# Drain of the pipeline: the last tile's one-hot rows get buffers of their own, and its routing, gather and transposes move earlier in the turn

A Trainium2 kernel in raw Bass, reviewed for correctness before it was run.

## The reference

~~~python
import numpy as np
import jax
import jax.numpy as jnp
def _softmax(x, axis=-1):
    return jax.nn.softmax(x, axis=axis)
def _gelu(x):
    return jax.nn.gelu(x, approximate=True)
def _silu(x):
    return jax.nn.silu(x)
def _sigmoid(x):
    return jax.nn.sigmoid(x)
def _layernorm(x, axis=-1, eps=1e-05):
    m = jnp.mean(x, axis=axis, keepdims=True)
    v = jnp.var(x, axis=axis, keepdims=True)
    return (x - m) / jnp.sqrt(v + eps)
def _scatter_add(tgt, idx, src, axis=0):
    return tgt.at[idx].add(src)
def _segment_sum(src, seg, n):
    return jax.ops.segment_sum(src, seg, n)
kernel_name = 'mk_flamingo_gated_d1_seqx_r8_52c833'
def setup_inputs(seed: int=0):
    np.random.seed(seed)
    _w = jnp.asarray
    def _rec_inputs():
        import jax
        import jax.numpy as jnp
        _rk = jax.random.key(seed)
        x = 7.22e-05 + 1 * jax.random.normal(jax.random.fold_in(_rk, 1), (64, 64, 256), jnp.float32)
        _lenS = 64 - jax.random.randint(jax.random.fold_in(_rk, 7), (64,), 0, max(1, 64 // 4) + 1, jnp.int32)
        _lenS2 = 64 - jax.random.randint(jax.random.fold_in(_rk, 8), (64,), 0, max(1, 64 // 4) + 1, jnp.int32)
        _ctx_512P = jax.random.normal(jax.random.fold_in(_rk, 11), (64, 16, 64), jnp.float32)
        _ctx_512c = jax.random.dirichlet(jax.random.fold_in(_rk, 511), 0.3 * jnp.ones((16,), jnp.float32), (64, 64))
        _ctx_512t = jnp.einsum('bsk,bkd->bsd', _ctx_512c, _ctx_512P)
        _ctx_512t = _ctx_512t * jax.lax.rsqrt(jnp.mean(jnp.square(_ctx_512t)) + 1e-12) * 0.953939
        ctx_512 = -0.000514642 + 1.00011 * (_ctx_512t + 0.3 * jax.random.normal(jax.random.fold_in(_rk, 611), (64, 64, 64), jnp.float32))
        _g = jax.random.normal(jax.random.fold_in(_rk, 9001), (2, 1), jnp.float32)
        _g = jnp.sign(_g) * jnp.maximum(jnp.abs(_g), 1.0) + (_g == 0) * 1.0
        g_xattn = _g[0]
        g_ffn = _g[1]
        return (x, ctx_512, g_xattn, g_ffn)
    x, ctx_512, g_xattn, g_ffn = _rec_inputs()
    def _L0_xattn_setup():
        import jax, jax.numpy as jnp
        import numpy as np
        B, S, H, NH, L = (2, 256, 256, 16, 64)
        HD = H // NH
        key = jax.random.key(seed)
        k1, k2, k3, k4, k5 = jax.random.split(key, 5)
        scale = 0.02
        return {'q': jax.random.normal(k1, (B, S, H), dtype=jnp.float32), 'latent_kv': jax.random.normal(k2, (B, S, L), dtype=jnp.float32), 'Wq': jax.random.normal(k3, (H, H), dtype=jnp.float32) * scale, 'Wkv_expand': jax.random.normal(k4, (2 * H, L), dtype=jnp.float32) * scale, 'Wout': jax.random.normal(k5, (H, H), dtype=jnp.float32) * scale}
    _L0_xattn_all = _L0_xattn_setup()
    _L0_xattn_in = {k: v for k, v in _L0_xattn_all.items() if k in ('Wq', 'Wkv_expand', 'Wout')}
    del _L0_xattn_all
    def _L0_ffn_setup():
        import jax, jax.numpy as jnp
        import numpy as np
        from jax import lax
        D_MODEL = 256
        D_CROSS = 1024
        D_RETR = 128
        D_PRIV = 128
        N_EXPERTS = 2048
        N_HEADS = 8
        K_PER_HEAD = 8
        NUM_KEYS = int(np.sqrt(N_EXPERTS))
        BATCH, SEQ = (2, 256)
        key = jax.random.key(seed)
        ks = jax.random.split(key, 10)
        s = 0.02
        return {'hidden_states': jax.random.normal(ks[0], (BATCH, SEQ, D_MODEL), jnp.float32), 'W_up': jax.random.normal(ks[1], (D_CROSS, D_MODEL), jnp.float32) * s, 'b_up': jnp.zeros((D_CROSS,), jnp.float32), 'W_down': jax.random.normal(ks[2], (D_PRIV, D_CROSS), jnp.float32) * s, 'b_down': jnp.zeros((D_PRIV,), jnp.float32), 'W_q': jax.random.normal(ks[3], (D_RETR * N_HEADS, D_PRIV), jnp.float32) * s, 'keys': jax.random.normal(ks[4], (N_HEADS, NUM_KEYS, 2, D_RETR // 2), jnp.float32) * s, 'down_embed': jax.random.normal(ks[5], (N_EXPERTS, D_PRIV), jnp.float32) * s, 'up_embed': jax.random.normal(ks[6], (N_EXPERTS, D_MODEL), jnp.float32) * s}
    _L0_ffn_all = _L0_ffn_setup()
    _L0_ffn_in = {k: v for k, v in _L0_ffn_all.items() if k in ('W_up', 'b_up', 'W_down', 'b_down', 'W_q', 'keys', 'down_embed', 'up_embed')}
    del _L0_ffn_all
    return {'x': x, 'ctx_512': ctx_512, 'g_xattn': g_xattn, 'g_ffn': g_ffn, 'L0_xattn_Wq': _L0_xattn_in['Wq'], 'L0_xattn_Wkv_expand': _L0_xattn_in['Wkv_expand'], 'L0_xattn_Wout': _L0_xattn_in['Wout'], 'L0_ffn_W_up': _L0_ffn_in['W_up'], 'L0_ffn_b_up': _L0_ffn_in['b_up'], 'L0_ffn_W_down': _L0_ffn_in['W_down'], 'L0_ffn_b_down': _L0_ffn_in['b_down'], 'L0_ffn_W_q': _L0_ffn_in['W_q'], 'L0_ffn_keys': _L0_ffn_in['keys'], 'L0_ffn_down_embed': _L0_ffn_in['down_embed'], 'L0_ffn_up_embed': _L0_ffn_in['up_embed']}
def reference(x, ctx_512, g_xattn, g_ffn, L0_xattn_Wq, L0_xattn_Wkv_expand, L0_xattn_Wout, L0_ffn_W_up, L0_ffn_b_up, L0_ffn_W_down, L0_ffn_b_down, L0_ffn_W_q, L0_ffn_keys, L0_ffn_down_embed, L0_ffn_up_embed):
    import jax
    import jax.numpy as jnp
    def _L0_xattn_ref(q, latent_kv, Wq, Wkv_expand, Wout):
        import jax, jax.numpy as jnp
        import numpy as np
        B, S, H, NH, L = (2, 256, 256, 16, 64)
        HD = H // NH
        b, sq, _ = q.shape
        sk = latent_kv.shape[1]
        qp = q @ Wq.T
        kv = latent_kv @ Wkv_expand.T
        k, v = jnp.split(kv, 2, axis=-1)
        qh = qp.reshape(b, sq, NH, HD).transpose(0, 2, 1, 3)
        kh = k.reshape(b, sk, NH, HD).transpose(0, 2, 1, 3)
        vh = v.reshape(b, sk, NH, HD).transpose(0, 2, 1, 3)
        inv_sqrt_d = 1.0 / jnp.sqrt(jnp.float32(HD))
        scores = jnp.einsum('bhqd,bhkd->bhqk', qh, kh) * inv_sqrt_d
        causal = jnp.tril(jnp.ones((sq, sk), dtype=bool))
        scores = jnp.where(causal, scores, jnp.finfo(scores.dtype).min)
        attn = jax.nn.softmax(scores, axis=-1)
        out = jnp.einsum('bhqk,bhkd->bhqd', attn, vh)
        out = out.transpose(0, 2, 1, 3).reshape(b, sq, H)
        return out @ Wout.T
    def _L0_ffn_ref(hidden_states, W_up, b_up, W_down, b_down, W_q, keys, down_embed, up_embed):
        import jax, jax.numpy as jnp
        import numpy as np
        from jax import lax
        D_MODEL = 256
        D_CROSS = 1024
        D_RETR = 128
        D_PRIV = 128
        N_EXPERTS = 2048
        N_HEADS = 8
        K_PER_HEAD = 8
        NUM_KEYS = int(np.sqrt(N_EXPERTS))
        BATCH, SEQ = (2, 256)
        b, t, _ = hidden_states.shape
        act = jax.nn.silu
        h = act(jnp.einsum('btd,cd->btc', hidden_states, W_up) + b_up)
        h = jnp.einsum('btc,pc->btp', h, W_down) + b_down
        q = jnp.einsum('btp,rp->btr', h, W_q)
        q = q.reshape(b, t, 2, N_HEADS, D_RETR // 2).transpose(2, 0, 1, 3, 4)
        sim = jnp.einsum('pbthn,hkpn->pbthk', q, keys)
        scores, idx = lax.top_k(sim, K_PER_HEAD)
        sx, sy = (scores[0], scores[1])
        ix, iy = (idx[0], idx[1])
        all_scores = (sx[..., :, None] + sy[..., None, :]).reshape(b, t, N_HEADS, K_PER_HEAD * K_PER_HEAD)
        all_indices = (ix[..., :, None] * NUM_KEYS + iy[..., None, :]).reshape(b, t, N_HEADS, K_PER_HEAD * K_PER_HEAD)
        sc, pk = lax.top_k(all_scores, K_PER_HEAD)
        indices = jnp.take_along_axis(all_indices, pk, axis=-1)
        de = down_embed[indices]
        ue = up_embed[indices]
        z = jnp.einsum('btd,bthkd->bthk', h, de)
        z = act(z * jax.nn.softmax(sc, axis=-1))
        out = jnp.einsum('bthk,bthkd->btd', z, ue)
        return out
    x = x + jnp.tanh(g_xattn[0]) * _L0_xattn_ref(_layernorm(x, axis=-1), ctx_512, L0_xattn_Wq, L0_xattn_Wkv_expand, L0_xattn_Wout)
    x = x + jnp.tanh(g_ffn[0]) * _L0_ffn_ref(_layernorm(x, axis=-1), L0_ffn_W_up, L0_ffn_b_up, L0_ffn_W_down, L0_ffn_b_down, L0_ffn_W_q, L0_ffn_keys, L0_ffn_down_embed, L0_ffn_up_embed)
    return x
_drawn_inputs = setup_inputs
def setup_inputs(seed=0):
    import zlib
    import numpy as np
    out = dict(_drawn_inputs(seed))
    spreads = {'L0_ffn_b_up': (0.0, 0.8), 'L0_ffn_b_down': (0.0, 0.8)}
    factors = {'ctx_512': 2.803,
     'L0_xattn_Wq': 8.0,
     'L0_ffn_W_up': 8.0,
     'L0_ffn_W_down': 8.0,
     'L0_ffn_W_q': 8.0,
     'L0_ffn_keys': 8.0,
     'L0_ffn_down_embed': 8.0,
     'L0_ffn_up_embed': 8.0}
    for name, (base, spread) in spreads.items():
        noise = np.random.default_rng([zlib.crc32(name.encode()), seed]).standard_normal(out[name].shape)
        drawn = base * np.exp(spread * noise) if base else spread * noise
        out[name] = jnp.asarray(drawn.astype(out[name].dtype))
    for name, factor in factors.items():
        out[name] = (out[name] * factor).astype(out[name].dtype)
    return out
~~~

## The kernel before

This version passed the check below.

Parts that the change does not touch are left out, as marked.

~~~python
import concourse.bass as bass
from concourse import mybir
from contextlib import ExitStack
TOKENS, DM, CTX = 4096, 256, 64
SEQ, HEADS, HD = 64, 16, 16
DUP, DP = 1024, 128
RH, NK, K8 = 8, 45, 8
SLOTS = RH * K8
NE, R = 2048, 128
C = NE // R
TILE = 128
TILES = TOKENS // TILE
Q = TILE // 2
EPS = 1e-5
MASKED = -1e30
def flamingo_layer(nc, x, ctx_512, g_xattn, g_ffn, Wq, Wkv, Wout, W_up, b_up, W_down, b_down, W_r,
                   keys, down_embed, up_embed, out):
    F, H, U = mybir.dt.float32, mybir.dt.bfloat16, mybir.dt.uint32
    ALU, ACT, AX = mybir.AluOpType, mybir.ActivationFunctionType, mybir.AxisListType
    x_d = x.rearrange("b s d -> (b s) d").rearrange("(t p) d -> t p d", p=TILE)
    ctx_d = ctx_512.rearrange("b s d -> (b s) d").rearrange("(t p) d -> t p d", p=TILE)
    out_d = out.rearrange("b s d -> (b s) d").rearrange("(t p) d -> t p d", p=TILE)
    rows_d = nc.dram_tensor("expert_rows", (2, Q, 2, SLOTS), H, kind="Internal").ap()
    es = ExitStack()
    with es:
        def sb(name, shape, dt=F):
            return es.enter_context(nc.sbuf_tensor(name, shape, dt))
        def sem(name):
            return es.enter_context(nc.semaphore(name))
# ... lines 30 to 66 left out
        P = sb("P", [128, HEADS, SEQ])
        PT = sb("PT", [128, 8, TILE])
# ... lines 69 to 100 left out
        exr = sb("exr", [128, RH, 1])
        c_sm = sb("c_sm", [128, 2, Q, 2], H)
        p_sm = sb("p_sm", [128, 2, Q])
        hot_rT = sb("hot_rT", [R, Q, 2 * SLOTS], H)
        hot_r = sb("hot_r", [128, Q, R], H)
        hot_c = sb("hot_c", [128, Q, C], H)
        picked = sb("picked", [128, 2, 16, C])
        zs = sb("zs", [128, Q])
        zp = sb("zp", [128, Q])
        zt = sb("zt", [128, Q])
        u = sb("u", [128, Q])
        u_l = sb("u_l", [128, Q])
        u_ll = sb("u_ll", [128, Q])
        u_h = sb("u_h", [128, 3, Q, 2], H)
        uc = sb("uc", [128, 3, Q, 2 * C], H)
        coef = sb("coef", [R, C, 2, Q])
        up_pre_fill = coef[:, :, :, :].rearrange("r c h q -> r (c h q)")[:, 0:DUP].rearrange("p (a t) -> p a t", a=8)
        banks = [es.enter_context(nc.psum_tensor(f"bank{i}", [128, 512], F)) for i in range(8)]
        bT, bD, bG0, bG1, bS0, bS1, bP0, bP1 = banks
        bG, bS, bP = (bG0, bG1), (bS0, bS1), (bP0, bP1)
        gather_banks, late_gather_banks = (bG0, bG1, bG0, bG1), (bS0, bS1, bP0, bP1)
        wq_n = P[:, 0:8, :].rearrange("p h k -> p (h k)").rearrange("p (a k) -> p a k", a=2)
        wo_n = up_act[:, 0:4, :].rearrange("p a t -> p (a t)").rearrange("p (a k) -> p a k", a=2)
        wkv_n = PT[:, 0:4, :].rearrange("p a (b k) -> p a b k", b=2)
        z_flat = [z[:, n, :, :].rearrange("p t c -> p (t c)") for n in range(2)]
        zl_flat = [zl[:, n, :, :].rearrange("p t c -> p (t c)") for n in range(2)]
        wup_n = z_flat[0].rearrange("p (a k) -> p a k", a=8)
        wdn_n = z_flat[1][:, 0:DUP]
# ... lines 129 to 132 left out
        S = {n: sem(n) for n in (
# ... lines 134 to 145 left out
        class Tile:
# ... lines 147 to 160 left out
            def free(self, name, n=1):
                if self.t > 0:
                    self.eng.wait_ge(S[name], n * self.t)
            def free2(self, name):
                if self.t > 1:
                    self.eng.wait_ge(S[name], self.t - 1)
# ... lines 167 to 169 left out
        DEPTH = 5
# ... lines 171 to 202 left out
        WQ, WKV, WO, WUP, WDN, DE, KEYS = 0, 1, 2, range(3, 7), range(7, 9), range(9, 13), range(13, 15)
        BY_ACT = [WKV, *DE, *KEYS]
        def weights_bank(n):
            return bG[n % 2]
        def copy_weights(eng, n):
# ... lines 208 to 211 left out
            if n in BY_ACT:
                nc.scalar.activation(dst, src, ACT.Copy, scale=scale).then_inc(S["wT_act"], 1)
            elif scale == 1.0:
                nc.vector.tensor_copy(dst, src).then_inc(S["wT_dve"], 1)
            else:
                nc.vector.tensor_scalar(dst, src, scale, None, ALU.mult).then_inc(S["wT_dve"], 1)
        block = es.enter_context(nc.Block())
        @block.sync
        def _(sp):
            def turn(L, A, Fw, B, Ct, side):
                if L:
                    ls = 1 - side
                    L.free2("x1_ok")
                    sp.dma_start(xt[:, ls, :], x_d[L.t:L.t + 1, :, :].rearrange("a p d -> p (a d)")).then_inc(S[f"x_in{ls}"], 16)
                    L.free2("xT_pe")
                    sp.dma_start(ct[:, ls, :, :], ctx_d[L.t:L.t + 1, :, :].rearrange("a p d -> p a d").to_broadcast([128, 2, CTX])).then_inc(S[f"ctx_in{ls}"], 16)
                if B:
                    B.wait("rh_ok")
                    for half in range(2):
                        sp.dma_start(rows_d[side, :, half, :], r_h[half * Q:half * Q + Q, :]).then_inc(S["rows_out"], 16)
                    B.wait_dma("rows_out", 2)
                    B.free("g_pe3")
                    for part in range(2):
                        B.free(f"hotr_in{part}", 16)
                    for part in range(2):
                        qs = slice(part * Q // 2, (part + 1) * Q // 2)
                        sp.dma_start(hot_rT[:, qs, :].rearrange("r q s -> r (q s)"),
                                     rows_d[side:side + 1, qs, :, :].rearrange("b q h s -> b (q h s)").to_broadcast([128, Q * SLOTS]),
                                     ).then_inc(S[f"rows_in{part}"], 16)
                    B.free("w_pe3")
                    if B.last:
                        B.wait("g_pe3")
                    for part in range(2):
                        qs = slice(part * Q // 2, (part + 1) * Q // 2)
                        B.wait(f"hotrT{part}")
                        sp.dma_start_transpose(hot_r[:, qs, :], hot_rT[:, qs, :].rearrange("r q s -> r (q s)")).then_inc(S[f"hotr_in{part}"], 16)
                if Ct:
                    Ct.wait("y_ok")
                    sp.dma_start(out_d[Ct.t:Ct.t + 1, :, :].rearrange("a p d -> p (a d)"), x1k[:, 1 - side, :])\
                        .then_inc(S[f"y_out{1 - side}"], 16)
            sp.dma_start(wq_n, Wq.rearrange("(a p) k -> p a k", p=128)).then_inc(S["wq_in"], 16)
            start(sp, turn, 0)
            for rows in range(2):
                sp.dma_start(wkv_n[:, :, rows, :], Wkv.rearrange("(a p) k -> p a k", p=128)).then_inc(S["wkv_in"], 16)
            sp.dma_start(wo_n, Wout.rearrange("(a p) k -> p a k", p=128)).then_inc(S["wo_in"], 16)
            sp.dma_start(wup_n, W_up.rearrange("(a p) k -> p a k", p=128)).then_inc(S["wup_in"], 16)
            start(sp, turn, 1)
            sp.dma_start(gates[:, 0:1], g_xattn.rearrange("(a b) -> a b", b=1).to_broadcast([128, 1])).then_inc(S["small_in"], 16)
            sp.dma_start(gates[:, 1:2], g_ffn.rearrange("(a b) -> a b", b=1).to_broadcast([128, 1])).then_inc(S["small_in"], 16)
            sp.dma_start(bup_sb[:, :], b_up.rearrange("(a p) -> p a", p=128), allow_slow_non_contiguous=True).then_inc(S["small_in"], 16)
            sp.dma_start(bdn_sb[:, :], b_down.rearrange("(p a) -> p a", a=1)).then_inc(S["small_in"], 16)
            sp.dma_start(wdn_n, W_down).then_inc(S["wdn_in"], 16)
            sp.dma_start(de_n, down_embed.rearrange("(c r) d -> r c d", r=R)).then_inc(S["de_in"], 16)
            for s in range(2):
                sp.dma_start(wr_n[s * 64:s * 64 + 64, :, :],
                             W_r[s * 512:s * 512 + 512, :].rearrange("(h n) p -> n h p", n=64)).then_inc(S["router_in"], 16)
            sp.dma_start(keys_n[0:NK, :, :].rearrange("k h (s n) -> k h s n", s=2),
                         keys.rearrange("h k s n -> k h s n")).then_inc(S["router_in"], 16)
            sp.dma_start(ue[:, :, :], up_embed.rearrange("(c r) d -> r c d", r=R)).then_inc(S["ue_in"], 16)
            pipeline(sp, turn)
            for side in range(2):
                sp.wait_ge(S[f"y_out{side}"], 16 * (TILES // 2))
        @block.gpsimd
        def _(pool):
            def turn(L, A, Fw, B, Ct, side):
# ... lines 277 to 281 left out
                    nc.gpsimd.tensor_tensor(rstdb[:, :], vepsb[:, :], minus_half[:, :], ALU.pow).then_inc(S["lrstd_ok"], 1)
                if Fw:
                    Fw.wait("z_sb3")
                    Fw.free2("g_pe3")
                    Fw.wait("sums_ok")
                    if A:
                        A.wait("xn2_ok")
                    if L:
                        L.wait("xn_ok")
                    if Fw.last:
                        Fw.wait("rh_ok")
                    nc.gpsimd.tensor_tensor(zl[:, 1 - side, :, :], z[:, 1 - side, :, :], top_half(z[:, 1 - side, :, :]), ALU.subtract).then_inc(S["zl_ok"], 1)
                    Fw.wait("zl_ok")
                    nc.gpsimd.tensor_tensor(zll[:, 1 - side, :, :], zl[:, 1 - side, :, :], top_half(zl[:, 1 - side, :, :]), ALU.subtract).then_inc(S["zll_ok"], 1)
            steps = [0]
            def step(ins):
                ins.then_inc(S["const_step"], 1)
                steps[0] += 1
                pool.wait_ge(S["const_step"], steps[0])
            small = dict(allow_small_or_imprecise_dtypes=True)
            step(nc.gpsimd.memset(ident[:, :], 0.0))
            step(nc.gpsimd.memset(minus_half[:, :], -0.5))
            nc.gpsimd.affine_select(out=ident[:, :], in_=ident[:, :], compare_op=ALU.not_equal, fill=1.0,
                                    base=0, pattern=[[-1, 128]], channel_multiplier=1).then_inc(S["ident_ok"], 1)
            start(pool, turn, 0)
# ... lines 307 to 319 left out
            pool.wait_ge(S["ident_ok"], 1)
            nc.gpsimd.tensor_copy(ident_h[:, :], ident[:, :]).then_inc(S["consts"], 1)
            step(nc.gpsimd.memset(uc[:, :, :, :], 0.0))
            step(nc.gpsimd.iota(col_iota[:, :], pattern=[[1, C]], base=0, channel_multiplier=0, **small))
            step(nc.gpsimd.iota(a_iota[:, :, :], pattern=[[1, K8], [0, 2 * SLOTS]], base=0, channel_multiplier=0, **small))
            nc.gpsimd.iota(p_iota[:, :], pattern=[[0, 1]], base=0, channel_multiplier=1, **small).then_inc(S["consts"], 1)
            start(pool, turn, 1)
            pipeline(pool, turn)
        @block.scalar
        def _(act):
            def turn(L, A, Fw, B, Ct, side):
                def copy(dst, src, done, scale=1.0):
                    nc.scalar.activation(dst, src, ACT.Copy, scale=scale).then_inc(S[done], 1)
                def up_silu(n):
                    Fw.wait(f"up_pe{n}")
# ... lines 335 to 363 left out
                def similarities(s):
                    Fw.free2("top_i")
                    Fw.wait(f"sim_pe{s}")
                    copy(sims[:, 1 - side, RH * s:RH * s + RH, :], bP[s][:, 0:RH * NK].rearrange("t (h k) -> t h k", h=RH), f"sim_sb{s}")
                def exps(half):
                    A.wait(f"max{half}")
                    A.free("rinv_ok")
                    for n in range(8):
                        h = 8 * (n // 4) + 4 * half + n % 4
                        last = nc.scalar.activation(P[:, h, :], bS[half][:, SEQ * n:SEQ * n + SEQ], ACT.Exp, bias=smax[:, h:h + 1],
                                                    accum_out=rsum[:, h:h + 1])
                    last.then_inc(S[f"exp{half}"], 1)
                def probs_T(n):
                    A.wait(f"pt_pe{n}")
                    A.free("rT_pe")
                    copy(PT[:, :, :].rearrange("p (a g j) t -> p g a j t", a=2, g=2)[:, n, :, :, :], bP[n][:, :].rearrange("p (a j t) -> p a j t", a=2, j=2), f"pt_sb{n}")
                def coef_copy(k):
                    Ct.wait(f"w_pe{k}")
                    if k == 0:
                        Ct.free("out_pe")
                    copy(coef[:, :, :, 16 * k:16 * k + 16], (bS if Ct.last else bG)[k % 2][:, :].rearrange("r (q h c) -> r c h q", q=16, h=2), f"w_sb{k}")
                def z_copy(n):
                    if n == 0:
                        Fw.free2("g_pe3")
                        Fw.free2("zll_ok")
                    Fw.wait(f"z_pe{n}")
                    copy(z[:, 1 - side, :, 4 * n:4 * n + 4], bS[n % 2][:, :].rearrange("r (c t) -> r t c", c=4), f"z_sb{n}")
                def repeat_top(T):
                    T.wait("top_i")
                    T.free("pick_ok")
                    copy(top_rep[:, :, :, :], topi[:, :, :].rearrange("p l a -> p a l").unsqueeze(3).to_broadcast([128, K8, 2 * RH, K8]), "rep_ok")
                def expert_exp(T):
                    T.wait("dif_ok")
                    T.free("p_ok")
                    nc.scalar.activation(ex[:, :, :], dif[:, :, :], ACT.Exp).then_inc(S["ex_ok"], 1)
                if A:
                    A.wait("xT_pe")
                    A.free("q_pe")
                    copy(xnT[:, :, :], bT[:, 0:256].rearrange("p (a t) -> p a t", a=2), "xT_sb")
                    A.wait("xT_pe")
                    A.free("v_pe")
                    copy(ctxT[:, :, :, :], bT[:, 256:384].rearrange("l (b k) -> l b k", b=2)
                         .unsqueeze(2).to_broadcast([2 * CTX, 2, 2, SEQ]), "ctxT_sb")
                if B and Ct and not B.last:
                    repeat_top(B)
# ... lines 409 to 437 left out
                if A and not Fw:
                    act.wait_ge(S["small_in"], 64)
                    nc.scalar.activation(gates[:, :], gates[:, :], ACT.Tanh).then_inc(S["gate_done"], 1)
                    act.wait_ge(S["gate_done"], 1)
                    nc.scalar.activation(gates[:, 1:2], gates[:, 1:2], ACT.Copy, scale=0.5).then_inc(S["gate_done"], 1)
                if A:
                    exps(0)
# ... lines 445 to 454 left out
                if Fw:
                    Fw.wait("hid_pe")
                    Fw.free("z_pe3")
                    nc.scalar.activation(hT[:, :], bD[:, 0:TILE], ACT.Identity, bias=bdn_sb[:, 0:1],
                                         scale=1.0 if Ct else 0.5).then_inc(S["hid_sb"], 1)
                if A:
                    probs_T(0)
                    probs_T(1)
                    A.wait("rinv_ok")
                    A.free("rT_pe")
                    copy(r_wide[:, :, :], rinv[:, :].unsqueeze(2).to_broadcast([128, HEADS, HD]), "rw_ok")
                if Fw and Fw.t == 0:
                    for n in KEYS:
# ... lines 468 to 471 left out
                if A:
                    A.wait("rT_pe")
                    A.free("o_ok")
                    copy(rT[:, :, :], bD[:, 256:512].rearrange("d (a q) -> d a q", a=2), "rT_sb")
                if A and not Fw:
                    for n in DE:
                        copy_weights(act, n)
                if Fw:
                    similarities(0)
                    similarities(1)
                    z_copy(2)
                if Ct:
                    coef_copy(0)
                    coef_copy(1)
                    coef_copy(2)
                if Ct:
                    coef_copy(3)
                if Fw:
                    z_copy(3)
                if B:
                    B.wait("sm_pe")
                    B.free2("hotc")
                    for half in range(2):
                        rows, cols = slice(half * 64, half * 64 + 64), slice(half * Q, half * Q + Q)
                        src = bT[rows, 256:512].rearrange("p (n t) -> p n t", n=2)
                        nc.scalar.activation(c_sm[rows, side, :, :], src[:, 0, cols].unsqueeze(2).to_broadcast([64, Q, 2]), ACT.Copy)
                        last = nc.scalar.activation(p_sm[rows, side, :], src[:, 1, cols], ACT.Copy)
                    last.then_inc(S["sm_ok"], 1)
                if Fw and Fw.last:
                    repeat_top(Fw)
                    expert_exp(Fw)
                if A:
                    A.wait("x2T_pe")
                    A.free("up_pe1")
                    copy(xn2T[:, :, :], bG1[:, 0:256].rearrange("p (a t) -> p a t", a=2), "x2T_sb")
            start(act, turn, 0)
            copy_weights(act, WKV)
# ... lines 509 to 511 left out
        def _(dve):
            def turn(L, A, Fw, B, Ct, side):
                cs = 1 - side
                def gathered(k):
                    Ct.wait(f"g_pe{k}")
                    Ct.wait("hotc")
                    if k < 2:
                        Ct.free(f"zs{k + 2}")
                    else:
                        Ct.wait(f"zs{k - 2}")
                    for half in range(2):
                        rows = slice(64 * half, 64 * half + 64)
                        last = nc.vector.tensor_tensor(picked[rows, k % 2, :, :],
                                                       (late_gather_banks if Ct.late else gather_banks)[k][rows, :].rearrange("s (q h c) -> s q h c", q=16, h=2)[:, :, half, :],
                                                       hot_c[rows, 16 * k:16 * k + 16, :], ALU.mult)
                    last.then_inc(S[f"gm{k}"], 1)
                def gathered_sum(k):
                    Ct.wait(f"gm{k}")
                    nc.vector.tensor_reduce(zs[:, 16 * k:16 * k + 16], picked[:, k % 2, :, :], AX.X, ALU.add).then_inc(S[f"zs{k}"], 1)
                def hot_T(part):
                    qs = slice(part * Q // 2, (part + 1) * Q // 2)
                    B.wait_dma(f"rows_in{part}")
                    nc.vector.tensor_scalar(hot_rT[:, qs, :], hot_rT[:, qs, :], p_iota[:, 0:1], None, ALU.is_equal).then_inc(S[f"hotrT{part}"], 1)
                def coef_parts(n):
                    Ct.wait(f"uh{n + 1}")
                    Ct.free("w_pe3")
                    for half in range(2):
                        rows = slice(64 * half, 64 * half + 64)
                        last = nc.vector.tensor_tensor(uc[rows, n, :, C * half:C * half + C].rearrange("s q (c b) -> s q c b", b=2),
                                                       hot_c[rows, :, :].rearrange("s q (c b) -> s q c b", b=2),
                                                       u_h[rows, n, :, :].unsqueeze(2).to_broadcast([64, Q, C // 2, 2]), ALU.mult)
                    last.then_inc(S[f"uc{n}"], 1)
                def scores_max(half):
                    A.wait("s_pe")
                    nc.vector.reduce_max(smax[:, :].rearrange("p (a g h) -> p g a h", a=2, g=2)[:, half, :, :],
                                         bS[half][:, :].rearrange("p (a h k) -> p a h k", a=2, h=4), AX.X,
                                         negate=True).then_inc(S[f"max{half}"], 1)
                def up_silu(n):
                    Fw.wait(f"tanh{n}")
                    nc.vector.scalar_tensor_tensor(up_act[:, 4 * n:4 * n + 4, :], up_t[:, 4 * n:4 * n + 4, :], 1.0,
                                                   up_pre_fill[:, 4 * n:4 * n + 4, :], ALU.add, ALU.mult).then_inc(S[f"act{n}"], 1)
                def best_keys():
# ... lines 554 to 558 left out
                    nc.vector.tensor_tensor(sums[:, :, :, :],
                                            top[:, 0:RH, :].unsqueeze(3).to_broadcast([128, RH, K8, K8]),
                                            top[:, RH:2 * RH, :].unsqueeze(2).to_broadcast([128, RH, K8, K8]), ALU.add).then_inc(S["sums_ok"], 1)
                def gates_of_slots():
                    B.wait("ex_ok")
                    nc.vector.reduce_sum(exs[:, :, 0], ex[:, :, :], AX.X).then_inc(S["exs_ok"], 1)
# ... lines 565 to 567 left out
                    B.free("sm_pe")
                    nc.vector.tensor_copy(sm_in[:, 0, :, :], rc_i[:, 1:2, :].to_broadcast([128, 2, SLOTS])).then_inc(S["rdup_ok"], 1)
                    B.wait("exr_ok")
                    B.free("sm_pe")
                    for half in range(2):
                        last = nc.vector.tensor_tensor(sm_in[:, 1, half, :].rearrange("p (h k) -> p h k", h=RH), ex[:, :, :],
                                                       exr[:, :, :].to_broadcast([128, RH, K8]), ALU.mult)
                    last.then_inc(S["p_ok"], 1)
                def searches():
                    Fw.wait("sums_ok")
# ... lines 578 to 593 left out
                def decode(T):
# ... lines 595 to 606 left out
                    nc.vector.tensor_tensor(eq[:, :, :], ab_h[:, :].unsqueeze(1).to_broadcast([128, K8, 2 * SLOTS]),
                                            a_iota[:, :, :], ALU.is_equal).then_inc(S["eq_ok"], 1)
                    T.wait("eq_ok")
                    T.wait("rep_ok")
# ... lines 611 to 625 left out
                    T.free("rows_out", 32)
                    nc.vector.tensor_copy(r_h[:, :], rc_i[:, 0, :]).then_inc(S["rh_ok"], 1)
                if Ct:
                    Ct.wait("sm_ok")
                    nc.vector.tensor_tensor(
                        hot_c[:, :, :].rearrange("s q (c b) -> s q c b", b=2),
                        c_sm[:, cs, :, :].unsqueeze(2).to_broadcast([128, Q, C // 2, 2]),
                        col_iota[:, :].rearrange("s (c b) -> s c b", b=2).unsqueeze(1).to_broadcast([128, Q, C // 2, 2]), ALU.is_equal).then_inc(S["hotc"], 1)
                if B and Ct and not B.last:
                    decode(B)
# ... lines 636 to 652 left out
                if Ct:
# ... lines 654 to 659 left out
                    Ct.wait("zs3")
                    nc.vector.tensor_tensor(zp[:, :], zs[:, :], p_sm[:, cs, :], ALU.mult).then_inc(S["zp_ok"], 1)
                if A and not Fw:
                    for n in (WO, *WUP):
# ... lines 664 to 673 left out
                if Ct:
                    Ct.wait("u_ok")
                    nc.vector.tensor_copy(u_h[:, 0, :, :], u[:, :].unsqueeze(2).to_broadcast([128, Q, 2])).then_inc(S["uh1"], 1)
                    Ct.wait("uh1")
                    nc.vector.tensor_tensor(u_l[:, :], u[:, :], u_h[:, 0, :, 0], ALU.subtract).then_inc(S["ul_ok"], 1)
                    Ct.wait("ul_ok")
                    nc.vector.tensor_copy(u_h[:, 1, :, :], u_l[:, :].unsqueeze(2).to_broadcast([128, Q, 2])).then_inc(S["uh2"], 1)
                if Ct:
                    Ct.wait("uh2")
                    nc.vector.tensor_tensor(u_h[:, 2, :, :], u_l[:, :].unsqueeze(2).to_broadcast([128, Q, 2]), u_h[:, 1, :, :], ALU.subtract).then_inc(S["uh3"], 1)
                    coef_parts(0)
                    coef_parts(1)
                    coef_parts(2)
                if A:
                    A.wait("rT_sb")
                    A.free("wo_pe")
                    nc.vector.tensor_tensor(oT[:, :, :], bD[:, 0:256].rearrange("d (a q) -> d a q", a=2), rT[:, :, :], ALU.mult).then_inc(S["o_ok"], 1)
                if A and not Fw:
                    copy_weights(dve, WDN[1])
                if Fw and Fw.t == 0:
                    dve.wait_ge(S["simw_pe"], 1)
                    for s in range(2):
                        last = nc.vector.tensor_copy(simW[:, s, :], bG[s][:, 0:RH * NK])
                    last.then_inc(S["simw_done"], 1)
                if Fw and Ct:
                    best_keys()
                if B:
                    gates_of_slots()
                if L:
                    L.wait_dma_side(f"x_in{1 - side}")
                    nc.vector.bn_stats(st6[:, :], xt[:, 1 - side, :]).then_inc(S["stats"], 1)
                if L:
                    L.wait("stats")
                    nc.vector.bn_aggr(mv[:, :], st6[:, :]).then_inc(S["stats2"], 1)
                if L:
                    L.wait("stats2")
                    nc.vector.tensor_scalar(veps[:, :], mv[:, 1:2], EPS, None, ALU.add).then_inc(S["eps_ok"], 1)
                if B and Ct:
                    hot_T(0)
                    hot_T(1)
                if A:
                    A.wait("wo_pe")
                    A.free2("x1k_ok")
                    if not Fw:
                        dve.wait_ge(S["gate_done"], 2)
                    nc.vector.scalar_tensor_tensor(x1[:, side, :], bD[:, 0:DM], gates[:, 0:1], xt[:, side, :],
                                                   ALU.mult, ALU.add).then_inc(S["x1_ok"], 1)
# ... lines 721 to 723 left out
                if A:
                    A.wait("lstats")
                    nc.vector.bn_aggr(mvb[:, :], st6b[:, :]).then_inc(S["lstats2"], 1)
                    A.wait("lstats2")
                    nc.vector.tensor_scalar(vepsb[:, :], mvb[:, 1:2], EPS, None, ALU.add).then_inc(S["leps_ok"], 1)
                if L:
                    L.wait("rstd_ok")
# ... lines 731 to 756 left out
        def _(pe):
# ... lines 758 to 776 left out
            def turn(L, A, Fw, B, Ct, side):
                cs = 1 - side
                def gather(T, zs, k):
                    bank = (late_gather_banks if T.late else gather_banks)[k]
                    if k % 2 == 0:
                        T.wait(f"hotrT{k // 2}")
                    if k == 0:
                        T.wait("zll_ok")
                        if not T.late:
                            T.free("y_ok")
                    if T.last:
                        T.free(f"gm{k}")
                    elif T.late:
                        pe.wait_ge(S[("z_sb2", "z_sb3", "sim_sb0", "sim_sb1")[k]], TILES)
                    elif k >= 2:
                        T.wait(f"gm{k - 2}")
                    parts = [zz[:, zs, :, :].bitcast(H)[:, :, 1::2] for zz in (z, zl)] + [zll[:, zs, :, :]]
                    for q in range(16 * k, 16 * k + 16):
                        for n, part in enumerate(parts):
                            last = mm(bank[:, 32 * (q - 16 * k):32 * (q - 16 * k) + 32], hot_rT[:, q, :],
                                      part.rearrange("r (h q) c -> r h q c", h=2)[:, :, q, :], start=(n == 0), stop=(n == 2))
                    last.then_inc(S[f"g_pe{k}"], 1)
                def scatter(k):
                    if k == 0:
                        for n in range(3):
                            Ct.wait(f"uc{n}")
                    Ct.wait_dma(f"hotr_in{k // 2}")
                    bank = (bS if Ct.last else bG)[k % 2]
                    if k >= 2:
                        Ct.wait(f"w_sb{k - 2}")
                    elif Ct.last:
                        Ct.wait(f"gm{k}")
                    elif not Ct.late:
                        Ct.wait(f"gm{k + 2}")
                    elif k == 0:
                        Ct.free("y_ok")
                    for q in range(16 * k, 16 * k + 16):
                        for n in range(3):
                            last = mm(bank[:, 32 * (q - 16 * k):32 * (q - 16 * k) + 32], hot_r[:, q, :], uc[:, n, q, :],
                                      start=(n == 0), stop=(n == 2))
                    last.then_inc(S[f"w_pe{k}"], 1)
                def up(n):
                    Fw.wait("x2T_sb")
                    Fw.free(f"z_sb{2 + n}")
                    if Fw.t == 0:
                        pe.wait_ge(S["wT_dve"], 6)
                    bank = bS[n] if Ct else bG[n]
                    for m in range(4):
                        c = 4 * n + m
                        for k in range(2):
                            last = mm(bank[:, 128 * m:128 * m + 128], WupT[:, k, 128 * c:128 * c + 128], xn2T[:, k, :],
                                      start=(k == 0), stop=(k == 1))
                    last.then_inc(S[f"up_pe{n}"], 1)
                def scores():
# ... lines 831 to 842 left out
                    for half in range(2):
                        for g in range(2):
                            rows = slice(64 * g, 64 * g + 64)
                            for s in range(2):
                                last = mm(bS[g][64 * s:64 * s + 64, 256 * half:256 * half + 256], qT[rows, half, 64 * s:64 * s + 64],
                                          k_diag[rows, half, s, :, :].rearrange("p h k -> p (h k)"), start=False, stop=half == 1)
                    last.then_inc(S["s_pe"], 1)
                def dense(n):
# ... lines 851 to 855 left out
                    for m in range(4):
                        c = 4 * n + m
                        last = mm(bS[n % 2][:, 128 * m:128 * m + 128], deT[:, R * c:R * c + R], hT[:, :], start=True, stop=True)
                    last.then_inc(S[f"z_pe{n}"], 1)
                def similarity(s):
                    Fw.wait("hid_sb")
                    Fw.free(f"sim_sb{s}")
                    if A:
                        A.wait(f"pt_sb{s}")
                    mm(bP[s][:, 0:RH * NK], hT[:, :], simW[:, s, :], start=True, stop=True).then_inc(S[f"sim_pe{s}"], 1)
                def probs_T(n):
                    A.wait(f"exp{n}")
                    if n == 0:
                        A.wait("v_sb0")
                        A.wait("v_sb1")
                    if Fw:
                        Fw.free(f"sim_sb{n}")
                    for j in range(4):
                        hp = 4 * (j // 2) + 2 * n + j % 2
                        last = nc.tensor.transpose(bP[n][:, 128 * j:128 * j + 128],
                                                   P[:, 2 * hp:2 * hp + 2, :].rearrange("p h k -> p (h k)"), ident[:, :])
                    last.then_inc(S[f"pt_pe{n}"], 1)
                def inputs_T(T, ctx_side):
                    T.wait("xn_ok")
                    T.wait_dma_side(f"ctx_in{ctx_side}")
                    if B:
                        B.wait("sm_ok")
                    for k in range(2):
                        nc.tensor.transpose(bT[:, 128 * k:128 * k + 128], xn1[:, 128 * k:128 * k + 128], ident[:, :])
                    nc.tensor.transpose(bT[:, 256:384], ct[:, ctx_side, :, :].rearrange("p b d -> p (b d)"), ident[:, :]).then_inc(S["xT_pe"], 1)
                def normed_T():
                    A.wait("xn2_ok")
# ... lines 888 to 970 left out
                if A:
# ... lines 972 to 983 left out
                    for a in range(2):
                        last = mm(bD[:, 256 + 128 * a:384 + 128 * a], r_wide[:, 8 * a:8 * a + 8, :].rearrange("q h d -> q (h d)"), ident[:, :],
                                  start=True, stop=True)
                    last.then_inc(S["rT_pe"], 1)
# ... lines 988 to 992 left out
                    dense(2)
                    pe.wait_ge(S["simw_done"], 1)
                if Fw:
                    similarity(0)
                    similarity(1)
                if Fw and not Ct and Fw.t > 0:
                    output()
                if Fw and Fw.t > 0:
                    dense(2)
                if Ct:
                    scatter(0)
                    scatter(1)
                    scatter(2)
                if Ct:
                    scatter(3)
                if A and (Ct or not Fw):
                    output()
                if A and not Fw:
                    for n in DE:
                        transpose_weights(n)
                if Fw:
                    dense(3)
                if B:
                    B.wait("rdup_ok")
                    B.wait("p_ok")
                    for n in range(2):
                        last = nc.tensor.transpose(bT[:, 256 + 128 * n:384 + 128 * n], sm_in[:, n, :, :].rearrange("p a s -> p (a s)"), ident[:, :])
                    last.then_inc(S["sm_pe"], 1)
                if B and B.last:
                    for k in range(4):
                        gather(B, side, k)
                if Ct:
                    Ct.wait("w_sb3")
                    if Ct.last:
                        Ct.free("y_ok")
                    if Ct.t == 0:
                        pe.wait_ge(S["ue_in"], 16)
                    for c in range(C):
                        if c == 3 * C // 4:
                            if A:
                                normed_T()
                            if L:
                                inputs_T(L, 1 - side)
                        last = mm(bG0[:, 0:DM], coef[:, c, :, :].rearrange("r h q -> r (h q)"), ue[:, c, :], start=(c == 0), stop=(c == C - 1))
                    last.then_inc(S["out_pe"], 1)
                if not Ct:
# ... lines 1039 to 1046 left out
_INS = ["x", "ctx_512", "g_xattn", "g_ffn", "L0_xattn_Wq", "L0_xattn_Wkv_expand", "L0_xattn_Wout", "L0_ffn_W_up",
        "L0_ffn_b_up", "L0_ffn_W_down", "L0_ffn_b_down", "L0_ffn_W_q", "L0_ffn_keys", "L0_ffn_down_embed",
        "L0_ffn_up_embed"]
def kernel(**inputs):
# ... lines 1051 to 1056 left out
    for name in _INS:
        a = _np.ascontiguousarray(inputs[name])
        arrays[f"in_{name}"] = a
        args.append(nc.dram_tensor(f"in_{name}", a.shape, _mybir.dt.from_np(a.dtype), kind="ExternalInput").ap())
    args.append(nc.dram_tensor("out", (64, 64, 256), _mybir.dt.float32, kind="ExternalOutput").ap())
# ... lines 1062 to 1065 left out
~~~

## The change

In the drain, the last tile's expert one-hots no longer wait for `hot_rT` and `hot_r` to come free. They are built in `WupT` and `deT`, which are dead after the last `dense(3)`, and transposed into side 0 of `z` and `zl`, which is dead after the previous tile's gather. With that dependency gone, slot softmax, `hot_T`, `slots_T` and `gather` of the last tile run ahead of the previous tile's `scatter`. This shortens the serial tail of the kernel.

~~~diff
--- before.py
+++ after.py
@@ -114,8 +114,13 @@
         u_h = sb("u_h", [128, 3, Q, 2], H)
         uc = sb("uc", [128, 3, Q, 2 * C], H)
         coef = sb("coef", [R, C, 2, Q])
         up_pre_fill = coef[:, :, :, :].rearrange("r c h q -> r (c h q)")[:, 0:DUP].rearrange("p (a t) -> p a t", a=8)
+        hot_rT_parts = [hot_rT[:, p * Q // 2:(p + 1) * Q // 2, :] for p in range(2)]
+        hot_r_parts = [hot_r[:, p * Q // 2:(p + 1) * Q // 2, :] for p in range(2)]
+        last_rT_parts = [b.bitcast(H).rearrange("r (q s) -> r q s", q=Q // 2)
+                         for b in (WupT[:, :, :].rearrange("p k n -> p (k n)"), deT[:, :])]
+        last_r_parts = [b[:, 0, :, :].rearrange("r t c -> r (t c)").bitcast(H).rearrange("s (q r) -> s q r", q=Q // 2) for b in (z, zl)]
         banks = [es.enter_context(nc.psum_tensor(f"bank{i}", [128, 512], F)) for i in range(8)]
         bT, bD, bG0, bG1, bS0, bS1, bP0, bP1 = banks
         bG, bS, bP = (bG0, bG1), (bS0, bS1), (bP0, bP1)
         gather_banks, late_gather_banks = (bG0, bG1, bG0, bG1), (bS0, bS1, bP0, bP1)
@@ -229,23 +234,24 @@
                     B.wait("rh_ok")
                     for half in range(2):
                         sp.dma_start(rows_d[side, :, half, :], r_h[half * Q:half * Q + Q, :]).then_inc(S["rows_out"], 16)
                     B.wait_dma("rows_out", 2)
-                    B.free("g_pe3")
-                    for part in range(2):
-                        B.free(f"hotr_in{part}", 16)
+                    if B.last:
+                        B.wait("z_pe3")
+                    else:
+                        B.free("g_pe3")
+                        for part in range(2):
+                            B.free(f"hotr_in{part}", 16)
+                    rT, rows = (last_rT_parts, last_r_parts) if B.last else (hot_rT_parts, hot_r_parts)
                     for part in range(2):
                         qs = slice(part * Q // 2, (part + 1) * Q // 2)
-                        sp.dma_start(hot_rT[:, qs, :].rearrange("r q s -> r (q s)"),
+                        sp.dma_start(rT[part].rearrange("r q s -> r (q s)"),
                                      rows_d[side:side + 1, qs, :, :].rearrange("b q h s -> b (q h s)").to_broadcast([128, Q * SLOTS]),
                                      ).then_inc(S[f"rows_in{part}"], 16)
-                    B.free("w_pe3")
-                    if B.last:
-                        B.wait("g_pe3")
+                    B.free("g_pe3" if B.last else "w_pe3")
                     for part in range(2):
-                        qs = slice(part * Q // 2, (part + 1) * Q // 2)
                         B.wait(f"hotrT{part}")
-                        sp.dma_start_transpose(hot_r[:, qs, :], hot_rT[:, qs, :].rearrange("r q s -> r (q s)")).then_inc(S[f"hotr_in{part}"], 16)
+                        sp.dma_start_transpose(rows[part], rT[part].rearrange("r q s -> r (q s)")).then_inc(S[f"hotr_in{part}"], 16)
                 if Ct:
                     Ct.wait("y_ok")
                     sp.dma_start(out_d[Ct.t:Ct.t + 1, :, :].rearrange("a p d -> p (a d)"), x1k[:, 1 - side, :])\
                         .then_inc(S[f"y_out{1 - side}"], 16)
@@ -287,10 +293,8 @@
                     if A:
                         A.wait("xn2_ok")
                     if L:
                         L.wait("xn_ok")
-                    if Fw.last:
-                        Fw.wait("rh_ok")
                     nc.gpsimd.tensor_tensor(zl[:, 1 - side, :, :], z[:, 1 - side, :, :], top_half(z[:, 1 - side, :, :]), ALU.subtract).then_inc(S["zl_ok"], 1)
                     Fw.wait("zl_ok")
                     nc.gpsimd.tensor_tensor(zll[:, 1 - side, :, :], zl[:, 1 - side, :, :], top_half(zl[:, 1 - side, :, :]), ALU.subtract).then_inc(S["zll_ok"], 1)
             steps = [0]
@@ -387,8 +391,17 @@
                         Fw.free2("g_pe3")
                         Fw.free2("zll_ok")
                     Fw.wait(f"z_pe{n}")
                     copy(z[:, 1 - side, :, 4 * n:4 * n + 4], bS[n % 2][:, :].rearrange("r (c t) -> r t c", c=4), f"z_sb{n}")
+                def slots_sm():
+                    B.wait("sm_pe")
+                    B.free2("hotc")
+                    for half in range(2):
+                        rows, cols = slice(half * 64, half * 64 + 64), slice(half * Q, half * Q + Q)
+                        src = bT[rows, 256:512].rearrange("p (n t) -> p n t", n=2)
+                        nc.scalar.activation(c_sm[rows, side, :, :], src[:, 0, cols].unsqueeze(2).to_broadcast([64, Q, 2]), ACT.Copy)
+                        last = nc.scalar.activation(p_sm[rows, side, :], src[:, 1, cols], ACT.Copy)
+                    last.then_inc(S["sm_ok"], 1)
                 def repeat_top(T):
                     T.wait("top_i")
                     T.free("pick_ok")
                     copy(top_rep[:, :, :, :], topi[:, :, :].rearrange("p l a -> p a l").unsqueeze(3).to_broadcast([128, K8, 2 * RH, K8]), "rep_ok")
@@ -479,25 +492,20 @@
                 if Fw:
                     similarities(0)
                     similarities(1)
                     z_copy(2)
+                if B and B.last:
+                    slots_sm()
                 if Ct:
                     coef_copy(0)
                     coef_copy(1)
                     coef_copy(2)
                 if Ct:
                     coef_copy(3)
                 if Fw:
                     z_copy(3)
-                if B:
-                    B.wait("sm_pe")
-                    B.free2("hotc")
-                    for half in range(2):
-                        rows, cols = slice(half * 64, half * 64 + 64), slice(half * Q, half * Q + Q)
-                        src = bT[rows, 256:512].rearrange("p (n t) -> p n t", n=2)
-                        nc.scalar.activation(c_sm[rows, side, :, :], src[:, 0, cols].unsqueeze(2).to_broadcast([64, Q, 2]), ACT.Copy)
-                        last = nc.scalar.activation(p_sm[rows, side, :], src[:, 1, cols], ACT.Copy)
-                    last.then_inc(S["sm_ok"], 1)
+                if B and not B.last:
+                    slots_sm()
                 if Fw and Fw.last:
                     repeat_top(Fw)
                     expert_exp(Fw)
                 if A:
@@ -528,11 +536,11 @@
                 def gathered_sum(k):
                     Ct.wait(f"gm{k}")
                     nc.vector.tensor_reduce(zs[:, 16 * k:16 * k + 16], picked[:, k % 2, :, :], AX.X, ALU.add).then_inc(S[f"zs{k}"], 1)
                 def hot_T(part):
-                    qs = slice(part * Q // 2, (part + 1) * Q // 2)
+                    rT = (last_rT_parts if B.last else hot_rT_parts)[part]
                     B.wait_dma(f"rows_in{part}")
-                    nc.vector.tensor_scalar(hot_rT[:, qs, :], hot_rT[:, qs, :], p_iota[:, 0:1], None, ALU.is_equal).then_inc(S[f"hotrT{part}"], 1)
+                    nc.vector.tensor_scalar(rT, rT, p_iota[:, 0:1], None, ALU.is_equal).then_inc(S[f"hotrT{part}"], 1)
                 def coef_parts(n):
                     Ct.wait(f"uh{n + 1}")
                     Ct.free("w_pe3")
                     for half in range(2):
@@ -680,8 +688,12 @@
                     nc.vector.tensor_copy(u_h[:, 1, :, :], u_l[:, :].unsqueeze(2).to_broadcast([128, Q, 2])).then_inc(S["uh2"], 1)
                 if Ct:
                     Ct.wait("uh2")
                     nc.vector.tensor_tensor(u_h[:, 2, :, :], u_l[:, :].unsqueeze(2).to_broadcast([128, Q, 2]), u_h[:, 1, :, :], ALU.subtract).then_inc(S["uh3"], 1)
+                    if B and B.last:
+                        gates_of_slots()
+                        hot_T(0)
+                        hot_T(1)
                     coef_parts(0)
                     coef_parts(1)
                     coef_parts(2)
                 if A:
@@ -696,9 +708,9 @@
                         last = nc.vector.tensor_copy(simW[:, s, :], bG[s][:, 0:RH * NK])
                     last.then_inc(S["simw_done"], 1)
                 if Fw and Ct:
                     best_keys()
-                if B:
+                if B and not B.last:
                     gates_of_slots()
                 if L:
                     L.wait_dma_side(f"x_in{1 - side}")
                     nc.vector.bn_stats(st6[:, :], xt[:, 1 - side, :]).then_inc(S["stats"], 1)
@@ -707,9 +719,9 @@
                     nc.vector.bn_aggr(mv[:, :], st6[:, :]).then_inc(S["stats2"], 1)
                 if L:
                     L.wait("stats2")
                     nc.vector.tensor_scalar(veps[:, :], mv[:, 1:2], EPS, None, ALU.add).then_inc(S["eps_ok"], 1)
-                if B and Ct:
+                if B and Ct and not B.last:
                     hot_T(0)
                     hot_T(1)
                 if A:
                     A.wait("wo_pe")
@@ -792,9 +804,9 @@
                         T.wait(f"gm{k - 2}")
                     parts = [zz[:, zs, :, :].bitcast(H)[:, :, 1::2] for zz in (z, zl)] + [zll[:, zs, :, :]]
                     for q in range(16 * k, 16 * k + 16):
                         for n, part in enumerate(parts):
-                            last = mm(bank[:, 32 * (q - 16 * k):32 * (q - 16 * k) + 32], hot_rT[:, q, :],
+                            last = mm(bank[:, 32 * (q - 16 * k):32 * (q - 16 * k) + 32], (last_rT_parts if T.last else hot_rT_parts)[k // 2][:, q % (Q // 2), :],
                                       part.rearrange("r (h q) c -> r h q c", h=2)[:, :, q, :], start=(n == 0), stop=(n == 2))
                     last.then_inc(S[f"g_pe{k}"], 1)
                 def scatter(k):
                     if k == 0:
@@ -811,9 +823,9 @@
                     elif k == 0:
                         Ct.free("y_ok")
                     for q in range(16 * k, 16 * k + 16):
                         for n in range(3):
-                            last = mm(bank[:, 32 * (q - 16 * k):32 * (q - 16 * k) + 32], hot_r[:, q, :], uc[:, n, q, :],
+                            last = mm(bank[:, 32 * (q - 16 * k):32 * (q - 16 * k) + 32], (last_r_parts if Ct.last else hot_r_parts)[k // 2][:, q % (Q // 2), :], uc[:, n, q, :],
                                       start=(n == 0), stop=(n == 2))
                     last.then_inc(S[f"w_pe{k}"], 1)
                 def up(n):
                     Fw.wait("x2T_sb")
@@ -862,8 +874,14 @@
                     Fw.free(f"sim_sb{s}")
                     if A:
                         A.wait(f"pt_sb{s}")
                     mm(bP[s][:, 0:RH * NK], hT[:, :], simW[:, s, :], start=True, stop=True).then_inc(S[f"sim_pe{s}"], 1)
+                def slots_T():
+                    B.wait("rdup_ok")
+                    B.wait("p_ok")
+                    for n in range(2):
+                        last = nc.tensor.transpose(bT[:, 256 + 128 * n:384 + 128 * n], sm_in[:, n, :, :].rearrange("p a s -> p (a s)"), ident[:, :])
+                    last.then_inc(S["sm_pe"], 1)
                 def probs_T(n):
                     A.wait(f"exp{n}")
                     if n == 0:
                         A.wait("v_sb0")
@@ -998,8 +1016,12 @@
                 if Fw and not Ct and Fw.t > 0:
                     output()
                 if Fw and Fw.t > 0:
                     dense(2)
+                if B and B.last:
+                    slots_T()
+                    for k in range(4):
+                        gather(B, side, k)
                 if Ct:
                     scatter(0)
                     scatter(1)
                     scatter(2)
@@ -1011,17 +1033,10 @@
                     for n in DE:
                         transpose_weights(n)
                 if Fw:
                     dense(3)
-                if B:
-                    B.wait("rdup_ok")
-                    B.wait("p_ok")
-                    for n in range(2):
-                        last = nc.tensor.transpose(bT[:, 256 + 128 * n:384 + 128 * n], sm_in[:, n, :, :].rearrange("p a s -> p (a s)"), ident[:, :])
-                    last.then_inc(S["sm_pe"], 1)
-                if B and B.last:
-                    for k in range(4):
-                        gather(B, side, k)
+                if B and not B.last:
+                    slots_T()
                 if Ct:
                     Ct.wait("w_sb3")
                     if Ct.last:
                         Ct.free("y_ok")
~~~

## The check

The check is the build for the chip, then a run in the instruction-level simulator with its race detector on. The run must end, and the outputs must be finite and agree with the reference within bounds. The ways it can end:

A. it passes
B. a data race: two accesses to the same memory (SBUF, PSUM or DRAM) that nothing orders, a PSUM bank conflict among them
C. a semaphore race: a wait that different increments can meet, or an increment or clear that is not ordered with a wait and can change what the wait sees
D. deadlock or hang: instructions wait on each other for ever, whether the build finds the cycle, the simulator stops, or the run times out
E. NaN or inf turns up in an output or on the way
F. wrong values: finite, but they differ from the reference by more than the check allows
G. a read of memory that was never written or still holds another tile's data, or an access out of bounds
H. the build refuses the kernel: no space, an operand or instruction that the hardware rules do not allow, or a check of the builder such as low-precision accumulation
I. the chip stops the program with an error

## The review, before the run

The sides give the stages: with A = t, the others are L = t+1, Fw = t-1, B = t-2, Ct = t-3. The only turn whose schedule changes much has B = 31, Ct = 30 and A, Fw, L empty.

**`WupT` and `deT` as `last_rT_parts`.** The last readers are `up` and `dense(3)` of tile 31, one turn earlier. SP takes `B.wait("z_pe3")` before the row DMA, and `up` precedes it through the hidden-layer chain. Each region must hold 32*128 = 4096 bf16, which is 2048 fp32. The index pair `[k // 2][:, q % (Q // 2), :]` is right for q = 16k..16k+15. Safe.

**`z[:, 0]` and `zl[:, 0]` as `last_r_parts`.** Each is 128*16 fp32 = 4096 bf16. The last reader is `gather` of tile 30. SP waits `B.free("g_pe3" if B.last else "w_pe3")`, so `g_pe3` >= 31. This needs even tiles on side 0; the code that sets `side` is not shown. The chosen wait is consistent with that.

**PSUM.** `gather(31, k)` writes `bS0, bS1, bP0, bP1` after `T.free(f"gm{k}")`, i.e. after DVE has read tile 30's products. `scatter(30)` uses `bG`. `slots_T(31)` overwrites `bT[:, 256:512]` after `rdup_ok` and `p_ok`. DVE raises those after waiting on `sm_ok` of tile 30 for `hotc`. Safe.

**Deadlock.**
- DVE `gates_of_slots` needs `ex_ok`, raised by ACT in the turn before.
- `hot_T` needs `rows_in`, which needs only `rh_ok`, `rows_out` and `z_pe3`.
- PE `gather(31)` needs `hotrT` and `zll_ok`.
- ACT `slots_sm` needs `sm_pe`, issued before `scatter(30)`.

No cycle appears. Dropping Pool's `rh_ok` wait removes no visible data dependency.

**`rows_in{part}`.** Before tile 31's load, SP has already waited `hotrT{part}` of tile 30, which follows DVE's wait on tile 30's load. The increments stay ordered.

**`hotr_in{part}`.** This is the doubtful place. Every earlier tile had two guards:
- `B.free(f"hotr_in{part}", 16)` let SP see the previous transpose complete.
- `B.free("w_pe3")` held the new transpose until the previous tile's scatter had passed its own wait.

For B = 31 both are gone. They were removed because the data buffers differ, but the semaphore is still the same one.

With numbers: tile 30's part-0 transpose takes `hotr_in0` from 480 to 496. PE's `scatter(0)` of tile 30 waits `Ct.wait_dma(f"hotr_in{k // 2}")`, i.e. >= 496. Tile 31's part-0 transpose adds 16 more to the same semaphore. SP issues it after `rh_ok`, `rows_out`, `z_pe3`, `g_pe3` >= 31 and `hotrT0` of tile 31.

None of those waits on `hotr_in0`, the semaphore of tile 30's transpose. On PE, `gather(31)` now comes before `scatter(30)`, so the first shown wait for tile 30's transpose comes after everything that releases tile 31's transpose. If both were in flight, 496 could be made of, say, 8 + 8 increments. `scatter(30)` would then read `hot_r` before it has fully landed.

The Trainium skill's page "DMA: Bandwidth & Descriptors" says that DMAs on one issuing engine do not complete in FIFO order. It also says that two in flight on one semaphore let a wait pass early, and it asks for one semaphore per in-flight slot. The kernel follows this elsewhere with `rows_in{part}`, `hotr_in{part}` and `x_in{ls}`. In simulated time tile 30's transposes probably finish long before, so the values would be right; a detector that reasons by order should still object if nothing orders the two.

**Numerics.** The arithmetic is the same, and bf16 one-hots of 0 and 1 are exact.

Least trusted: the `hotr_in0`/`hotr_in1` increments of tile 31 against PE's waits for tile 30.

Chances: A 29%, B 9%, C 53%, D 2%, E 1%, F 2%, G 1%, H 2%, I 1%.

Forecast: C

## The result

The version failed with a data race.

~~~text
RaceCondition: Single-core race (core 0)
WRITE(hot_c) without proper synchronization with prior op READ(hot_c) which is DVE instruction #3442, but this WRITE is only synchronized with DVE instructions through #3435.
Prior Instruction I-10770 : DVE TensorTensor wait:S[w_pe3]>=30 out=[dt.bfloat16@uc_set+4096:[[6144, 64], [32, 64], [1, 16]]] in=[dt.bfloat16@hot_c_set:[[1024, 64], [1, 1024]], dt.bfloat16@u_h_set+256:[[384, 64], [2, 64], [0, 8], [1, 2]]] op=AluOpType.mult 
Current Instruction I-10773 : DVE TensorTensor wait:S[sm_ok]>=32 out=[dt.bfloat16@hot_c_set:[[1024, 128], [1, 1024]]] in=[dt.bfloat16@c_sm_set+128:[[256, 128], [2, 64], [0, 8], [1, 2]], dt.bfloat16@col_iota_set:[[16, 128], [0, 64], [1, 16]]] op=AluOpType.is_equal  update:S[hotc]++1
~~~

## The repair

A later version passed the same check. Against the failing version:

~~~diff
--- before.py
+++ after.py
@@ -629,18 +629,20 @@
                     T.wait("e_ok")
                     nc.vector.tensor_scalar(rc_i[:, 0, :], e_i[:, :], R - 1, None, ALU.bitwise_and)
                     nc.vector.tensor_scalar(rc_i[:, 1, :], e_i[:, :], R.bit_length() - 1, None,
                                             ALU.logical_shift_right).then_inc(S["rci_ok"], 1)
                     T.wait("rci_ok")
                     T.free("rows_out", 32)
                     nc.vector.tensor_copy(r_h[:, :], rc_i[:, 0, :]).then_inc(S["rh_ok"], 1)
                 if Ct:
                     Ct.wait("sm_ok")
+                    if Ct.last:
+                        Ct.free("uc2")
                     nc.vector.tensor_tensor(
                         hot_c[:, :, :].rearrange("s q (c b) -> s q c b", b=2),
                         c_sm[:, cs, :, :].unsqueeze(2).to_broadcast([128, Q, C // 2, 2]),
                         col_iota[:, :].rearrange("s (c b) -> s c b", b=2).unsqueeze(1).to_broadcast([128, Q, C // 2, 2]), ALU.is_equal).then_inc(S["hotc"], 1)
                 if B and Ct and not B.last:
                     decode(B)
                 if Fw and not Ct:
                     up_silu(0)
                     if A:
~~~

## Why

The buffer is `hot_c`, the column one-hot of the tile at stage `Ct`. DVE writes it with the `is_equal` operation that updates `hotc`. DVE reads it in `gathered` and, last of all, in `coef_parts`. There is one copy, so the next tile's write must come after this tile's six `coef_parts` multiplies.

In its block only one wait stands before that write: `Ct.wait("sm_ok")`. It says that the new input in `c_sm` has landed. It does not name the readers of the old `hot_c`.

Before the change, those readers were covered indirectly. DVE ran `coef_parts(0)`, `coef_parts(1)` and `coef_parts(2)` for `Ct`, and later in the same turn `gates_of_slots()` for `B`. The last multiply of `gates_of_slots` raises `p_ok`. PE waits for `p_ok` and raises `sm_pe`; ACT waits for `sm_pe` and raises `sm_ok`. A DVE wait on `sm_ok` therefore also meant that DVE had passed `coef_parts` of the tile before.

For the last tile the change puts `gates_of_slots()`, `hot_T(0)` and `hot_T(1)` above the three `coef_parts` calls. `p_ok` of the last tile is now raised before those reads, and the chain to `sm_ok` no longer covers them.

The message fits this.
- `wait:S[w_pe3]>=30` is `Ct.free("w_pe3")` with `n * self.t` = 30, so the reader belongs to tile 30.
- `uc_set+4096` is n = 2, since 2 * 64 * 32 = 4096, with no offset for `C * half`. `u_h_set+256` agrees. The reader is `coef_parts(2)`, half 0.
- `S[sm_ok]>=32` is the 32nd increment, which is tile 31, the last of `TILES` = 32.

The instruction numbers fit as well, if waits are not counted. Take #3435 as the multiply that raises `p_ok`. Then `hot_T` is #3436 and #3437, `coef_parts(0)` is #3438 and #3439, `coef_parts(1)` is #3440 and #3441, and the first half of `coef_parts(2)` is #3442. The tool says the write is ordered only through #3435 and names #3442.

The repair adds `if Ct.last:` and `Ct.free("uc2")` before the write. For tile 31 this waits for `uc2` >= 31. `coef_parts(2)` raises `uc2` once per tile, on its second half, so the 31st increment belongs to tile 30. That instruction is the last of the six reads, so the wait covers them all. It is a true order between the readers and the writer, and does not merely silence the check. It cannot deadlock on program order, since DVE issues `coef_parts(2)` of tile 30 before the write. Earlier tiles need no such wait, because `if B and not B.last:` keeps their `gates_of_slots()` after `coef_parts`.

Both added lines belong to the cure, and nothing else was altered. The new homes in `WupT`, `deT`, `z` and `zl`, the SP waits and the earlier `slots_T`, `gather` and `slots_sm` are all unchanged in the version that passed.

The evidence does not settle why the tool names half 0 of `coef_parts(2)` when the other `coef_parts` reads after #3435 are as unordered by this count. Nor does it show why the shared `hotr_in` semaphores drew no complaint.

## On a chip

Probably only the checker objects. The Trainium skill's page "VectorE: DVE Perf Modes" models a Vector instruction as held until all earlier ones finish when its operands' start quadrant changes; the second half of `coef_parts(2)` starts at partition 64 and the `hot_c` write at partition 0, so the model holds either the write or an instruction between them. That page calls this a model with no vendor document behind it, it gives no measurement of a write after a read, and nothing here was run on a chip.

## The review in hindsight

The review forecast C and gave B 9%. `hot_c` is missing from its list of buffers, although the change moves code across that buffer's last readers.

The review came closest under PSUM: "DVE raises those after waiting on `sm_ok` of tile 30 for `hotc`. Safe." This is right for `bT`, and it checks what lies before `rdup_ok` and `p_ok`. What is missing is the other direction: the review does not ask which later waits had relied on `p_ok` being raised after `coef_parts`. The deadlock list then treats the moved `gates_of_slots` the same way, by its inputs: "DVE `gates_of_slots` needs `ex_ok`, raised by ACT in the turn before."

The printed code was enough to raise the suspicion, though the DVE lines left out could have held another wait. `coef_parts` reads `hot_c[rows, :, :]`, the write of `hot_c` has only `Ct.wait("sm_ok")` before it in its block, and the diff places `gates_of_slots()` above `coef_parts(0)`. Following `sm_ok` back through `sm_pe` to `p_ok` ends above the reads.

The review did use the right method on `hotr_in`: it asked which guards vanished when the order changed. The later version passed the same check with those lines unchanged, so that suspicion was not what this check objected to. Whether it could matter on a chip was not run.

## What to carry to other kernels

When an instruction that raises a semaphore moves earlier on its engine, follow that semaphore forward through the other engines to every wait it feeds. Each wait may lose the cover it had over the instructions that were jumped. For each jumped read, find the next write of the same buffer and name the wait or explicit drain that orders the two, even when both run on the same engine (PE aside, but for two PE writes from different row tiles of one tiling mode into one PSUM bank × quadrant); do the same for each jumped write and the next accesses of its buffer. If the only wait there announces a new input and its chain does not cover the last reader, add one on the last reader's own semaphore, as `Ct.free("uc2")` does here.
